# A change to a kernel

A Trainium2 kernel in raw Bass. Each change is traced through the code before it is run; then its result is given, and at the end why.

## The inputs

From the reference program:

~~~python
kernel_name = 'mk_adj_resnorm_d4_adj_r2_0cf339'
~~~

The reference program's inputs, by name, type and shape:

~~~text
x: float32 [32, 256, 128]
adj: float32 [256, 256]
L0_gnn_W1: float32 [256, 128]
L0_gnn_b1: float32 [256]
L0_gnn_g1: float32 [256]
L0_gnn_be1: float32 [256]
L0_gnn_W2: float32 [128, 256]
L0_gnn_b2: float32 [128]
L0_gnn_g2: float32 [128]
L0_gnn_be2: float32 [128]
L1_gnn_W_lin: float32 [128, 128]
L1_gnn_W_val: float32 [128, 128]
L1_gnn_a: float32 [4, 32]
L1_gnn_W_out: float32 [128, 128]
L1_gnn_src: int32 [256]
L1_gnn_dst: int32 [256]
L2_gnn_W1: float32 [128, 256]
L2_gnn_W2: float32 [256, 512]
L2_gnn_W3: float32 [512, 128]
L3_gnn_W: float32 [128, 128]
L3_gnn_a: float32 [256, 1]
~~~

## The kernel

This version passes the check below. Parts that the changes do not touch are left out, as marked.

~~~python
from contextlib import ExitStack
import concourse.bass as bass
from concourse import mybir
F32 = mybir.dt.float32
F32R = mybir.dt.float32r
I32 = mybir.dt.int32
ALU = mybir.AluOpType
ACT = mybir.ActivationFunctionType
AX_X = mybir.AxisListType.X
P = 128
B, N, D = 32, 256, 128
T = N // P
E = 256
# ... lines 14 to 16 left out
H0 = 256
H2A, H2B = 256, 512
GA, GB = H2A // P, H2B // P
Q = B // 2
IT = Q // 2
W = 2 * N
# ... lines 23 to 27 left out
def build(nc, x, adj, adj_t, w1_t, w2_t, bn_cols, wv_t, wq_t, a_head, wo_t, src,
          dst, edge_cols, l2w1, l2w2, l2w3, l3w, l3a, l3w_t, out):
    ctx = ExitStack()
    with ctx:
        def sb(name, shape, dt=F32, scope=ctx):
            return scope.enter_context(nc.sbuf_tensor(name, shape, dt))
        def sem(name):
            return ctx.enter_context(nc.semaphore(name))
        def hilo(name, shape, scope=ctx):
            return sb(name + "_hi", shape, F32R, scope), sb(name + "_lo", shape, F32R, scope)
# ... lines 38 to 45 stand in the diff
                scope = ctx if k == len(makers) - 1 else ExitStack()
                made.append(make(scope))
                if scope is not ctx:
                    scope.close()
            return made
        ident = sb("ident", [P, P])
        ones = sb("ones", [P, P])
        iota_row = sb("iota_row", [P, N])
        iota_col = sb("iota_col", [P, T])
        adjs, wv_lo = in_turn(lambda c: sb("adjs", [P, 2, T, N], scope=c), lambda c: sb("wv_lo", [P, 2, ET, 2, D], F32R, c))
        adj_sb, adjt_sb = adjs[:, 0], adjs[:, 1]
        a_hat, wv_hi = in_turn(lambda c: hilo("a_hat", [P, T, N], c), lambda c: sb("wv_hi", [P, 2, ET, 2, D], F32R, c))
        wgt = hilo("wgt", [P, T, N])
        mask = sb("mask", [P, T, N])
# ... lines 60 to 66 stand in the diff
        l2w1_s = hilo("l2w1_s", [P, H2A])
        l2w2_raw, xt3 = in_turn(lambda c: sb("l2w2_raw", [P, GA, H2B], scope=c), lambda c: sb("xt3", [P, 2, W], scope=c))
        l2w2_s = hilo("l2w2_s", [P, GA, H2B])
        l2w3_s = sb("l2w3_s", [P, GB, D])
        l3w_s = sb("l3w_s", [P, D])
        l3wt_s = sb("l3wt_s", [P, D])
        l3a_s = sb("l3a_s", [P, 2])
# ... lines 74 to 87 stand in the diff
        scope_x.close()
        keep_x = sb("keep_x", [P, Q, W])
        xn = keep_x[:].rearrange("p q (t j d) -> p q t j d", t=T, j=2)
        oraw = keep_x
        s_adj, s_small, s_edge, s_wts = sem("in_adj"), sem("in_small"), sem("in_edge"), sem("in_weights")
        pz = sem("constants")
        dc, pc = sem("setup_chain_vector"), sem("setup_chain_pool")
        deg_ready, deg_done, deg_root, a_hat_ready = sem("deg_ready"), sem("deg_done"), sem("deg_root"), sem("a_hat_ready")
        keys_compared, ranks_ready = sem("keys_compared"), sem("ranks_ready")
        edges_ranked, edges_sorted, sorted_out = sem("edges_ranked"), sem("edges_sorted"), sem("sorted_out")
        sel_ready, adj_dst_done, adj_dst_out = sem("sel_ready"), sem("adj_dst_done"), sem("adj_dst_out")
# ... lines 99 to 116 left out
        def wait_apart(eng, own, signal, value):
            if not isinstance(value, int):
                value = eng.snap(value)
            eng.wait_ge(own, 1)
            eng.wait_ge(signal, value)
# ... lines 122 to 124 left out
        class LayerNorm:
            def __init__(self, tag):
                names = ("added", "stats", "mean", "var", "rstd", "done")
                self.added, self.stats, self.mean, self.var, self.rstd, self.done = (sem(f"ln{tag}_{k}") for k in names)
# ... lines 129 to 132 left out
        ln0, ln1, ln2, ln3 = (LayerNorm(k) for k in range(4))
        def ln_stats(dve, y, p, ln):
            wait_apart(dve, dc, ln.added, 2 * p + 2)
            for s in range(2):
                for k in range(4):
                    i = dve.bn_stats(ln.st[:, s, k, :], y(s, k // 2, k % 2))
            i.then_inc(ln.stats, 2)
            wait_apart(dve, dc, ln.stats, 2 * p + 2)
            for s in range(2):
                for k in range(4):
                    i = dve.bn_aggr(ln.ag[:, s, k, :], ln.st[:, s, k, :])
            i.then_inc(ln.mean, 1)
        def ln_var_eps(dve, p, ln):
            dve.wait_ge(ln.mean, p + 1)
            dve.tensor_scalar(ln.v[:].rearrange("p s k -> p (s k)"), ln.ag[:].rearrange("p s k c -> p (s k) c")[:, :, 1],
                              LN_EPS, None, ALU.add).then_inc(ln.var, 1)
        def ln_power(pool, p, ln):
            pool.wait_ge(ln.var, p + 1)
            pool.tensor_tensor(ln.r[:].rearrange("p s k -> p (s k)"), ln.v[:].rearrange("p s k -> p (s k)"), mhalf[:],
                               ALU.pow).then_inc(ln.rstd, 1)
        def ln_root(act, p, ln):
            act.wait_ge(ln.mean, p + 1)
            act.activation(ln.v[:].rearrange("p s k -> p (s k)"), ln.ag[:].rearrange("p s k c -> p (s k) c")[:, :, 1],
                           ACT.Sqrt, bias=eps[:]).then_inc(ln.var, 1)
        def ln_rstd(dve, p, ln):
            dve.wait_ge(ln.var, p + 1)
            dve.reciprocal(ln.r[:], ln.v[:]).then_inc(ln.rstd, 1)
        def ln_apply(dve, y, dst_of, p, s, ln):
            dve.wait_ge(ln.rstd, p + 1)
            for k in range(4):
                i = dve.tensor_scalar(dst_of(k // 2, k % 2), y(s, k // 2, k % 2), ln.ag[:, s, k, 0:1],
                                      ln.r[:, s, k:k + 1], ALU.subtract, ALU.mult)
            i.then_inc(ln.done, 1)
        def three(pe, o, lhs, rhs, start, stop):
# ... lines 167 to 176 stand in the diff
        sm_exp, sm_t1, sm_t2 = sem("softmax_exp"), sem("scores_turned"), sem("attn_turned")
        wv_ready, wv_hi_ok, wv_lo_ok, y1_done, y1_out, o1_done = sem("wv_ready"), sem("wv_hi_ok"), sem("wv_lo_ok"), sem("y1_done"), sem("y1_out"), sem("o1_done")
        xs_hi, xs_lo = sem("xs_hi"), sem("xs_lo")
# ... lines 180 to 188 left out
        exr_done, ext_hi_ok, ext_lo_ok = sem("ex_turned"), sem("ext_hi_ok"), sem("ext_lo_ok")
        x3_hi_ok, x3_lo_ok = sem("x3_hi_ok"), sem("x3_lo_ok")
        ax_done, ax_out, o3_done, r_step = sem("ax_done"), sem("ax_out"), sem("o3_done"), sem("r_step")
# ... lines 192 to 199 stand in the diff
        edge_f = sb("edge_f", [P, 2, E], scope=setup1)
        key_row = sb("key_row", [P, E], scope=setup1)
        less = sb("less", [P, ET, E], scope=setup1)
        ecol_bc = sb("ecol_bc", [P, 2, ET, P], scope=setup1)
        degm = sb("degm", [P, T, N], scope=setup1)
        dinv_bc = sb("dinv_bc", [P, N], scope=setup1)
        root_bc = sb("root_bc", [P, N], scope=setup1)
        at1 = sb("at1", [P, T, N], scope=setup1)
        setup1.close()
        late1 = ExitStack()
        y1t = sb("y1t", [P, 2, W], scope=late1)
        ext_hi = sb("ext_hi", [P, 2, 2, 2, N], F32R, late1)
# ... lines 212 to 219 stand in the diff
        sorted_bc = sb("sorted_bc", [P, 2, E], scope=setup2)
        ssrc = sb("ssrc", [P, T, E], scope=setup2)
        sdst = sb("sdst", [P, T, E], scope=setup2)
        prod = sb("prod", [P, T, E], scope=setup2)
        diff = sb("diff", [P, 2, E], scope=setup2)
        sq = sb("sq", [P, T, N], scope=setup2)
# ... lines 226 to 242 left out
        ri = sb("ri", [P, 2, 4])
        scope0 = ExitStack()
        hraw = sb("hraw", [P, H0 // P, Q, W], scope=scope0)
# ... lines 246 to 252 stand in the diff
        SMALL = 4
        HALF = P // 2
        SM_STEPS, SM_EXP, SM_RESULT = 10, 5, 9
        block = ctx.enter_context(nc.Block())
        @block.sync
        def _(sp):
            sp.dma_start(adj_sb, adj.rearrange("(t p) m -> p t m", p=P)).then_inc(s_adj, 16)
            sp.dma_start(adjt_sb, adj_t.rearrange("(t p) m -> p t m", p=P)).then_inc(s_adj, 16)
            def load_x(s, q, to):
                sp.dma_start(xin[:, s, 0, :, :], x_nat[:, 0, bass.ds(2 * q, 2), :]).then_inc(to[s], 16)
                sp.dma_start(xin[:, s, 1, :, :], x_nat[:, 1, bass.ds(2 * q, 2), :]).then_inc(to[s], 16)
# ... lines 264 to 266 left out
            sp.dma_start(w2t[:], w2_t.rearrange("(k p) o -> p k o", p=P)).then_inc(s_small, 16)
# ... lines 268 to 276 left out
            sp.wait_ge(x0_lo, Q)
            load_x(0, 0, x_in2)
            load_x(1, 1, x_in2)
            with sp.Fori(1, IT) as p:
                for s in range(2):
                    sp.wait_ge(ln0.added, 2 * p + s - 1)
                    load_x(s, 2 * p + s, x_in2)
            with sp.Fori(0, IT) as p:
                for s in range(2):
                    sp.wait_ge(ln3.done, 2 * p + s + 1)
# ... lines 287 to 291 left out
        def _(pool):
# ... lines 293 to 297 left out
            pool.memset(ident[:], 0.0).then_inc(pz, 1)
            pool.memset(ones[:], 1.0).then_inc(pz, 1)
            pool.memset(eps[:], LN_EPS).then_inc(pz, 1)
            pool.wait_ge(pz, 3)
            pool.affine_select(out=ident[:], in_=ident[:], compare_op=ALU.not_equal, fill=1.0, base=0,
                               pattern=[[-1, P]], channel_multiplier=1).then_inc(pz, 1)
            pool.memset(head_a[:], 0.0).then_inc(pz, 1)
            pool.iota(iota_row[:], pattern=[[1, N]], base=0, channel_multiplier=0,
                      allow_small_or_imprecise_dtypes=True).then_inc(pz, 1)
            pool.iota(iota_col[:], pattern=[[P, T]], base=0, channel_multiplier=1,
                      allow_small_or_imprecise_dtypes=True).then_inc(pz, 1)
            pool.memset(log_eps[:], LOG_EPS).then_inc(pz, 1)
            pool.memset(mhalf[:], -0.5).then_inc(pz, 1)
            pool.wait_ge(pz, 9)
# ... lines 312 to 318 stand in the diff
            pool.wait_ge(s_edge, 48)
            pool.tensor_copy(edge_f[:], edge_i[:])
            link(pool.tensor_copy(ecol_f[:], ecol_i[:]))
            pool.tensor_scalar(key_row[:], edge_f[:, 0, :], float(E), None, ALU.mult)
            link(pool.tensor_scalar(key_col[:], ecol_f[:, 0, :], float(E), None, ALU.mult))
            pool.tensor_tensor(key_row[:], key_row[:], iota_row[:, 0:E], ALU.add)
# ... lines 325 to 329 left out
            for t in range(ET):
                i = pool.tensor_scalar(perm[:, t, :], iota_row[:, 0:E], rank[:, t:t + 1], None, ALU.is_equal)
            for k in range(2):
                for t in range(ET):
# ... lines 334 to 340 stand in the diff
            for hl, raw in pairs:
                i = pool.tensor_tensor(hl[1][:], raw, hl[0][:], ALU.subtract)
            i.then_inc(weights_split, 1)
# ... lines 344 to 347 left out
            pool.tensor_tensor(wgt[1][:], sq[:], wgt[0][:], ALU.subtract).then_inc(wgt_ready, 1)
            pool.wait_ge(sorted_out, 1)
            for t in range(T):
                pool.tensor_scalar(ssrc[:, t, :], sorted_bc[:, 0, :], iota_col[:, t:t + 1], None, ALU.is_equal)
                pool.tensor_scalar(sdst[:, t, :], sorted_bc[:, 1, :], iota_col[:, t:t + 1], None, ALU.is_equal)
# ... lines 353 to 360 stand in the diff
            pool.tensor_scalar(reset[:], same[:], 1.0, BIG, ALU.subtract, ALU.mult)
# ... lines 362 to 373 stand in the diff
                v = vall[:, :, bass.ds(2 * q, 2), :].rearrange("p t j (h c) -> p t (j h) c", c=DH)
                w = wv[:, s].rearrange("p t j (h c) -> p t (j h) c", c=DH)
                for t in range(ET):
# ... lines 377 to 379 left out
            def split_x(p, s, first):
                q = 2 * p + s
                pool.wait_ge(ln1.done, q + 1)
                if not first:
                    pool.wait_ge(pt_done, q - 1)
                pool.tensor_copy(xs[0][:, s], xn[:, q]).then_inc(xs_hi, 1)
                wait_apart(pool, pz, xs_hi, q + 1)
                pool.tensor_tensor(xs[1][:, s], xn[:, q], xs[0][:, s], ALU.subtract).then_inc(xs_lo, 1)
            def take_x3(p, first):
                for s in range(2):
                    q = 2 * p + s
                    pool.wait_ge(ln2.done, q + 1)
                    if not first:
                        pool.wait_ge(t3_done, q - 1)
                    pool.tensor_copy(x3[:, s], xn[:, q]).then_inc(x3_ready, 1)
            def split_x3(p, first):
                for s in range(2):
                    q = 2 * p + s
                    if not first:
                        wait_apart(pool, pz, ax_done, q - 1)
                    pool.tensor_copy(x3_hi[:, s], xn[:, q]).then_inc(x3_hi_ok, 1)
                    wait_apart(pool, pz, x3_hi_ok, q + 1)
                    pool.tensor_tensor(x3_lo[:, s], xn[:, q], x3_hi[:, s], ALU.subtract).then_inc(x3_lo_ok, 1)
            def step(p, two_ahead=True, ahead=True, behind=True, two_behind=True):
# ... lines 404 to 414 left out
                if two_behind:
                    ln_power(pool, p - 2, ln3)
                if ahead:
                    split_x(p + 1, 1, False)
                if behind:
                    split_x3(p - 1, not two_behind)
            pool.wait_ge(ve_out, Q // 2)
# ... lines 422 to 428 stand in the diff
            for s in range(2):
                split_x(0, s, True)
            step(0, behind=False, two_behind=False)
            step(1, two_behind=False)
            pool.wait_ge(ve_out, Q)
# ... lines 434 to 444 left out
        def _(dve):
            steps = [0]
            def link(ins):
                steps[0] += 1
                ins.then_inc(dc, 1)
                dve.wait_ge(dc, steps[0])
            dve.wait_ge(pz, 4)
# ... lines 452 to 481 left out
            dve.tensor_tensor(a_hat[1][:], at1[:], a_hat[0][:], ALU.subtract).then_inc(a_hat_ready, 1)
            def x0_low(p):
                for s in range(2):
                    dve.wait_ge(x0_hi, 2 * p + s + 1)
                    dve.tensor_tensor(x0[1][:, s], xin[:, s], x0[0][:, s], ALU.subtract).then_inc(x0_lo, 1)
            def agg_low(p):
                for s in range(2):
                    dve.wait_ge(agg_hi, 2 * p + s + 1)
                    dve.tensor_tensor(aggt[1][:, s, :], bank(s)[:, 0, :], aggt[0][:, s, :], ALU.subtract).then_inc(agg_lo, 1)
            def h_stats(p):
                for s in range(2):
                    q = 2 * p + s
                    wait_apart(dve, dc, h_out, q + 1)
# ... lines 495 to 500 left out
            dve.tensor_reduce(rank[:], less[:], AX_X, ALU.add).then_inc(ranks_ready, 1)
# ... lines 502 to 509 left out
            dve.wait_ge(h_stat, Q)
# ... lines 511 to 530 left out
            with dve.Fori(0, IT) as p:
                for s in range(2):
                    q = 2 * p + s
                    dve.wait_ge(o_done, q + 1)
                    dve.tensor_copy(oraw[:, q, :], bank(s)[:, 0, :]).then_inc(o_out, 1)
                    wait_apart(dve, dc, o_out, q + 1)
                    dve.bn_stats(bst2[:, q, :], oraw[:, q, :]).then_inc(o_stat, 1)
# ... lines 538 to 580 stand in the diff
                ins.then_inc(sm, 1)
                dve.wait_ge(sm, ss[0])
            score, fwd, top, expo = (sc[0:HALF, k, :] for k in range(4))
            rev = slice(None, None, -1)
            def take_scores(half):
                dve.wait_ge(e_done, (half + 1) * Q // 2)
                sm_link(dve.tensor_copy(esb[:, half], bank(7)[:, 0, 0:2 * P].rearrange(
                    "p (t c) -> p t c", t=ET)[:, :, half * HALF:(half + 1) * HALF]))
            def maxima(half):
                dve.wait_ge(sm_t1, half + 1)
                dve.wait_ge(log_ready, 1)
                sm_link(dve.tensor_tensor(score, bank(6)[0:HALF, 0, 0:E], log_a[0:HALF], ALU.add))
                sm_link(dve.tensor_tensor_scan(fwd, reset[0:HALF, 0, :], score, -BIG, ALU.add, ALU.max))
                sm_link(dve.tensor_tensor_scan(top[:, rev], reset[0:HALF, 1, rev], fwd[:, rev], -BIG, ALU.add, ALU.max))
                sm_link(dve.tensor_tensor(score, score, top, ALU.subtract))
            def normalize(half):
                dve.wait_ge(sm_exp, half + 1)
                sm_link(dve.tensor_tensor_scan(fwd, same[0:HALF, 0, :], expo, 0.0, ALU.mult, ALU.add))
                sm_link(dve.tensor_tensor_scan(top[:, rev], reset[0:HALF, 1, rev], fwd[:, rev], -BIG, ALU.add, ALU.max))
                sm_link(dve.reciprocal(fwd, top))
                sm_link(dve.tensor_tensor(score, expo, fwd, ALU.mult))
            def take_attention(half):
# ... lines 603 to 645 stand in the diff
            def h1_low(p, s):
                dve.wait_ge(h1_hi, 2 * p + s + 1)
                dve.scalar_tensor_tensor(out=h1[1][:, s].rearrange("p j t f -> p (j t f)"),
                                         in0=bank(2 * s, 2).rearrange("p k c -> p (k c)"), scalar=0.0,
                                         in1=h1[0][:, s].rearrange("p j t f -> p (j t f)"),
                                         op0=ALU.max, op1=ALU.subtract).then_inc(h1_lo, 1)
            def qt_low(p, s):
                dve.wait_ge(qt_hi, 2 * p + s + 1)
                dve.tensor_tensor(qt[1][:, s], bank(2 * s, 2), qt[0][:, s], ALU.subtract).then_inc(qt_lo, 1)
            def s3_low(p, s):
                dve.wait_ge(s3_hi, 2 * p + s + 1)
                dve.tensor_tensor(s3[1][:, s], bank(s)[:, 0, :].rearrange("p (t j d) -> p t j d", t=T, j=2),
                                  s3[0][:, s], ALU.subtract).then_inc(s3_lo, 1)
            def scores3(p):
# ... lines 660 to 670 left out
                dve.tensor_tensor(zm[:, 0], m3[:], s1c[:], ALU.add).then_inc(m_step, 1)
# ... lines 672 to 681 left out
            def turned_low(p, slots=(0, 1)):
                for s in slots:
                    dve.wait_ge(ext_hi_ok, 2 * p + s + 1)
                    dve.tensor_tensor(ext_lo[:, s].rearrange("p j t n -> p (j t n)"),
                                      bank(2 * s, 2).rearrange("p k c -> p (k c)"),
                                      ext_hi[:, s].rearrange("p j t n -> p (j t n)"), ALU.subtract).then_inc(ext_lo_ok, 1)
            def weights3(p, first):
                if not first:
                    dve.wait_ge(ln3.added, 2 * p)
                dve.wait_ge(ex_ready, 2 * p + 2)
                dve.reciprocal(ri[:], rs[:]).then_inc(r_step, 1)
            def sum3(p, first):
                dve.wait_ge(r_step, p + 1)
                for s in range(2):
# ... lines 696 to 705 left out
                    i.then_inc(ln3.added, 1)
            def last_sum(s, t, j):
                return ob[:, s, t, j, :]
            def step(p, two_ahead=True, ahead=True, behind=True, two_behind=True, beside=None):
# ... lines 710 to 744 left out
                for s in range(2):
                    add(p, s, o2_done, 2 + s, ln2)
            def norm3(p):
                for s in range(2):
                    ln_apply(dve, last_sum, lambda t, j: last_sum(s, t, j), p, s, ln3)
            def layer2_first(p):
# ... lines 751 to 757 stand in the diff
            maxima(1)
            both_low(1)
            normalize(1)
            step(0, behind=False, two_behind=False, beside=take_attention)
# ... lines 762 to 785 left out
        def _(act):
            def x0_high(p):
                for s in range(2):
                    act.wait_ge(x_in[s], 32 * (p + 1))
                    act.activation(x0[0][:, s], xin[:, s], ACT.Copy).then_inc(x0_hi, 1)
            def agg_high(p):
                for s in range(2):
                    act.wait_ge(agg_done, 2 * p + s + 1)
                    act.activation(aggt[0][:, s, :], bank(s)[:, 0, :], ACT.Copy).then_inc(agg_hi, 1)
            def h_raw(p):
                for s in range(2):
                    q = 2 * p + s
                    act.wait_ge(h_done, q + 1)
                    act.activation(hraw[:, :, q, :], bank(2 + 2 * s, 2), ACT.Copy).then_inc(h_out, 1)
# ... lines 800 to 812 left out
            act.activation(sorted_col[:], bank(7)[:, 0, 0:ET], ACT.Copy).then_inc(sorted_out, 1)
# ... lines 814 to 823 left out
            act.activation(adj_dst[:], bank(6)[:, 0, :].rearrange("p (t e) -> p t e", t=T), ACT.Copy).then_inc(adj_dst_out, 1)
            bn_sqrt(slice(2, 3), 2)
            act.wait_ge(bn2_ready, 1)
            def bn_out(p, first):
                for s in range(2):
                    q = 2 * p + s
# ... lines 830 to 859 stand in the diff
                act.wait_ge(sm, half * SM_STEPS + SM_EXP)
                act.activation(sc[0:HALF, 3, :], sc[0:HALF, 0, :], ACT.Exp).then_inc(sm_exp, 1)
            def weighted_high(p, s, first):
                act.wait_ge(wv_ready, 2 * p + s + 1)
                if not first:
                    act.wait_ge(y1_done, 2 * p + s - 1)
                act.activation(wv_hi[:, s], wv[:, s], ACT.Copy).then_inc(wv_hi_ok, 1)
# ... lines 867 to 894 stand in the diff
            def pt_high(p, s):
                act.wait_ge(pt_done, 2 * p + s + 1)
                act.activation(pt[0][:, s, :], bank(4 + s)[:, 0, :], ACT.Copy).then_inc(pt_hi, 1)
# ... lines 898 to 901 left out
            def qt_high(p, s):
                act.wait_ge(qt_done, 2 * p + s + 1)
                act.activation(qt[0][:, s], bank(2 * s, 2), ACT.Copy).then_inc(qt_hi, 1)
# ... lines 905 to 907 left out
            def s3_high(p, s):
                act.wait_ge(s3_done, 2 * p + s + 1)
                act.activation(s3[0][:, s], bank(s)[:, 0, :].rearrange("p (t j d) -> p t j d", t=T, j=2),
                               ACT.Copy).then_inc(s3_hi, 1)
            def turned3(p):
                for s in range(2):
                    act.wait_ge(t3_done, 2 * p + s + 1)
                    act.activation(xt3[:, s, :], bank(4 + s)[:, 0, :], ACT.Copy).then_inc(xt3_out, 1)
# ... lines 916 to 929 left out
            def turned_exps(p, s):
                act.wait_ge(exr_done, 2 * p + s + 1)
                act.activation(ext_hi[:, s].rearrange("p j t n -> p (j t n)"),
                               bank(2 * s, 2).rearrange("p k c -> p (k c)"), ACT.Copy).then_inc(ext_hi_ok, 1)
            def attended(p, s):
                act.wait_ge(ax_done, 2 * p + s + 1)
                act.activation(axt[:, s, :], bank(2 * s)[:, 0, :], ACT.Copy).then_inc(ax_out, 1)
# ... lines 937 to 984 left out
        def _(pe):
# ... lines 986 to 1038 left out
            pe.wait_ge(sel_ready, 1)
# ... lines 1040 to 1045 left out
            pe.wait_ge(o_out, Q)
            def turn_out(p, first):
                for s in range(2):
# ... lines 1049 to 1095 stand in the diff
                    q = 2 * p + s
                    pe.wait_ge(l_ready, q + 1)
                    for e in range(ET):
                        for j in range(2):
                            i = pe.matmul(bank(7)[:, 0, bass.ds(e * P + HEADS * (2 * q + j), HEADS)],
# ... lines 1101 to 1116 stand in the diff
                for t in range(ET):
                    i = pe.transpose(bank(6)[0:HALF, 0, t * P:(t + 1) * P], esb[:, half, t, :], ident[:])
                i.then_inc(sm_t1, 1)
            def turn_attention(half):
                pe.wait_ge(sm, half * SM_STEPS + SM_RESULT)
                for t in range(ET):
# ... lines 1123 to 1140 stand in the diff
                    for n, (e, h) in enumerate((e, h) for e in range(ET) for h in (wv_hi, wv_lo)):
                        i = pe.matmul(bank(psum_bank)[:, 0, j * N:(j + 1) * N], h[:, s, e, j, :], sel_src_t[:, e, :],
                                      start=(n == 0), stop=(n == 3))
                i.then_inc(y1_done, 1)
# ... lines 1145 to 1236 left out
            def step(p, first=False, ahead=True, behind=True, two_behind=True, beside=None):
# ... lines 1238 to 1245 left out
                for s in range(2):
                    if ahead:
                        attend1(p + 1, s, 6 + s)
                    if not first:
                        if s == 0:
                            pe.wait_ge(s3_lo, 2 * p)
                        else:
                            pe.wait_ge(ln2.added, 2 * p)
# ... lines 1254 to 1258 left out
                for s in range(2):
# ... lines 1260 to 1262 left out
                    if s == 0 and ahead:
                        pe.wait_ge(ln1.added, 2 * (p + 2))
# ... lines 1265 to 1281 left out
                if two_behind:
                    pe.wait_ge(ln3.added, 2 * (p - 1))
                narrow(p, 1)
                if behind:
                    for s in range(2):
                        scores3(p - 1, s)
# ... lines 1288 to 1300 stand in the diff
            def last_attention(half):
                turn_attention(half)
                pe.wait_ge(sm, 2 * SM_STEPS)
            step(0, first=True, behind=False, two_behind=False, beside=last_attention)
# ... lines 1305 to 1309 left out
            pe.wait_ge(ln2.added, Q)
            pe.wait_ge(tm_done, Q - 2)
# ... lines 1312 to 1321 left out
            pe.wait_ge(ln3.added, Q - 2)
# ... lines 1323 to 1352 left out
~~~

## The check

Each version is built for the chip and then run in the instruction-level simulator with its race detector on. The run must end, and the outputs must be finite and agree with the reference within bounds. A version can fail by a data race, a semaphore race, a deadlock, NaN or inf, wrong values, a read of memory that it has not written, or a refusal by the build. The simulator fills memory that was never written with NaN and refuses most reads of bytes that still belong to an earlier tile.

## Change 1, to the kernel above

~~~diff
--- before.py
+++ after.py
@@ -38,8 +38,8 @@
         psum = ctx.enter_context(nc.psum_tensor("psum", [P, 8, 512], F32))
         def bank(k, n=1):
             return psum[:, k:k + n, :]
-        def vq_bank(s):
-            return bank(2 + 2 * s, 2).rearrange("p t (j c) -> p t j c", j=2)
+        def gathered_bank(s):
+            return bank(2 + 2 * s, 2)
         def in_turn(*makers):
             made = []
             for k, make in enumerate(makers):
@@ -60,7 +60,7 @@
         w1_raw, attn_t = in_turn(lambda c: sb("w1_raw", [P, H0], scope=c), lambda c: sb("attn_t", [P, ET, P], scope=c))
         x3_hi, (w1t, w2t, wvq) = in_turn(
             lambda c: sb("x3_hi", [P, 2, T, 2, D], F32R, c),
-            lambda c: (hilo("w1t", [P, H0], c), sb("w2t", [P, H0 // P, D], scope=c), hilo("wvq", [P, 2 * D], c)))
+            lambda c: (hilo("w1t", [P, H0], c), sb("w2t", [P, H0 // P, D], scope=c), sb("wvq", [P, 2, D], scope=c)))
         wot = sb("wot", [P, D])
         head_a = sb("head_a", [P, HEADS])
         l2w1_raw, esb = in_turn(lambda c: sb("l2w1_raw", [P, H2A], scope=c), lambda c: sb("esb", [P, 2, ET, P // 2], scope=c))
@@ -74,14 +74,11 @@
         wa = sb("wa", [P, 2])
         wa2_bc = sb("wa2_bc", [P, P])
         bnp = sb("bnp", [P, 9])
-        ext_lo, (sel_sum, sel_dst, reset, same) = in_turn(
+        ext_lo, (sel, reset, same) = in_turn(
             lambda c: sb("ext_lo", [P, 2, 2, 2, N], F32R, c),
-            lambda c: (sb("sel_sum", [P, T, E], F32R, c), sb("sel_dst", [P, T, E], F32R, c),
+            lambda c: (sb("sel", [P, T, 2, E], F32R, c),
                        sb("reset", [P, 2, E], scope=c), sb("same", [P, 2, E], scope=c)))
         sel_src_t = sb("sel_src_t", [P, ET, N], F32R)
-        scope_v = ExitStack()
-        wvq_raw = sb("wvq_raw", [P, 2, D], scope=scope_v)
-        scope_v.close()
         log_a = sb("log_a", [P, E])
         scope_x = ExitStack()
         x0 = hilo("x0", [P, 2, T, 2, D], scope_x)
@@ -167,10 +164,10 @@
             pe.matmul(o, lhs[0], rhs[0], start=start, stop=False)
             pe.matmul(o, lhs[0], rhs[1], start=False, stop=False)
             return pe.matmul(o, lhs[1], rhs[0], start=False, stop=stop)
-        bnt_ready, t1_done, x1_kept = sem("bnt_ready"), sem("t1_done"), sem("x1_kept")
-        t2_done, xt_hi, xt_lo = sem("t2_done"), sem("xt_hi"), sem("xt_lo")
-        vq_done, vq_hi_ok, vq_lo_ok = sem("vq_done"), sem("vq_hi"), sem("vq_lo")
-        g_done, z_ready, l_ready, e_done = sem("g_done"), sem("z_ready"), sem("l_ready"), sem("e_done")
+        bnt_ready, t1_done = sem("bnt_ready"), sem("t1_done")
+        x1_hi, x1_lo = sem("x1_hi"), sem("x1_lo")
+        g_done, g_out, e_done = sem("g_done"), sem("g_out"), sem("e_done")
+        z_done, z_ready, l_ready = sem("z_done"), sem("z_ready"), sem("l_ready")
         ve_done, ve_out = sem("ve_done"), sem("ve_out")
         x_in2 = [sem("x_again0"), sem("x_again1")]
         sm = sem("softmax_chain")
@@ -192,8 +189,8 @@
         stored = [sem("stored0"), sem("stored1")]
         x_nat = x.rearrange("b (t n) d -> n t b d", n=P)
         out_nat = out.rearrange("b (t n) d -> n t b d", n=P)
-        aggt, xt, pt, s3 = in_turn(lambda c: hilo("aggt", [P, 2, W], c), lambda c: hilo("xt", [P, 2, W], c),
-                                   lambda c: hilo("pt", [P, 2, W], c), lambda c: hilo("s3", [P, 2, T, 2, D], c))
+        aggt, pt, s3 = in_turn(lambda c: hilo("aggt", [P, 2, W], c),
+                               lambda c: hilo("pt", [P, 2, W], c), lambda c: hilo("s3", [P, 2, T, 2, D], c))
         x3_lo, l1 = in_turn(lambda c: sb("x3_lo", [P, 2, T, 2, D], F32R, c), lambda c: sb("l1", [P, 2, W], scope=c))
         setup1 = ExitStack()
         edge_i = sb("edge_i", [P, 2, E], I32, scope=setup1)
@@ -212,8 +209,7 @@
         axt = sb("axt", [P, 2, W], scope=late1)
         late1.close()
         bnt = sb("bnt", [P, 2, W])
-        y0 = sb("y0", [P, 2, T, 2, D])
-        x1r = sb("x1r", [P, 2, T, 2, D])
+        x1s = hilo("x1s", [P, 2, T, 2, D])
         z1 = sb("z1", [P, 2, W])
         setup2 = ExitStack()
         perm = sb("perm", [P, ET, E], scope=setup2)
@@ -246,7 +242,7 @@
         scope0.close()
         vall = sb("vall", [P, ET, B, D])
         scope3 = ExitStack()
-        vq = hilo("vq", [P, 2, T, 2, 2 * D], scope3)
+        g1 = sb("g1", [P, 2, 2, 2, E], scope=scope3)
         scope3.close()
         qt = hilo("qt", [P, 2, GA, W])
         h1, h2 = in_turn(lambda c: hilo("h1", [P, 2, 2, T, H2A], c), lambda c: sb("h2", [P, 2, GB, W], scope=c))
@@ -312,7 +308,7 @@
             for h in range(HEADS):
                 pool.dma_start(head_a[h * DH:(h + 1) * DH, h:h + 1],
                                a_head[h * DH:(h + 1) * DH, :]).then_inc(s_wts, 16)
-            for to, frm in ((wvq_raw[:, 0, :], wv_t), (wvq_raw[:, 1, :], wq_t), (wot[:], wo_t),
+            for to, frm in ((wvq[:, 0, :], wv_t), (wvq[:, 1, :], wq_t), (wot[:], wo_t),
                             (l2w1_raw[:], l2w1), (l2w2_raw[:], l2w2.rearrange("(k p) g -> p k g", p=P)),
                             (l2w3_s[:], l2w3.rearrange("(k p) g -> p k g", p=P)), (l3w_s[:], l3w), (l3wt_s[:], l3w_t)):
                 pool.dma_start(to, frm).then_inc(s_wts, 16)
@@ -334,7 +330,7 @@
                     i = pool.tensor_scalar(ecol_bc[:, k, t, :], ones[:], ecol_f[:, k, t:t + 1], None, ALU.mult)
             i.then_inc(edges_ranked, 1)
             pool.wait_ge(s_wts, 16 * 12)
-            pairs = ((wvq, wvq_raw[:].rearrange("p a b -> p (a b)")), (l2w1_s, l2w1_raw[:]), (l2w2_s, l2w2_raw[:]))
+            pairs = ((l2w1_s, l2w1_raw[:]), (l2w2_s, l2w2_raw[:]))
             for hl, raw in pairs:
                 i = pool.tensor_copy(hl[0][:], raw)
             link(i)
@@ -353,8 +349,8 @@
             for t in range(ET):
                 pool.tensor_scalar(sel_src_t[:, t, :], iota_row[:], sorted_col[:, t:t + 1], None, ALU.is_equal)
             link(pool.memset(diff[:], 1.0))
-            pool.tensor_tensor(sel_sum[:], ssrc[:], sdst[:], ALU.add)
-            pool.tensor_copy(sel_dst[:], sdst[:]).then_inc(sel_ready, 1)
+            pool.tensor_tensor(sel[:, :, 0, :], ssrc[:], sdst[:], ALU.add)
+            pool.tensor_copy(sel[:, :, 1, :], sdst[:]).then_inc(sel_ready, 1)
             pool.tensor_tensor(diff[:, 0, 1:E], sorted_bc[:, 0, 1:E], sorted_bc[:, 0, 0:E - 1], ALU.subtract)
             link(pool.tensor_tensor(diff[:, 1, 0:E - 1], sorted_bc[:, 0, 1:E], sorted_bc[:, 0, 0:E - 1], ALU.subtract))
             link(pool.tensor_scalar(same[:], diff[:], 0.0, None, ALU.is_equal))
@@ -362,12 +358,22 @@
             pool.tensor_scalar(wa2_bc[:], ones[:], wa[:, 1:2], None, ALU.mult).then_inc(wa2_ready, 1)
             pool.wait_ge(adj_dst_out, 1)
             pool.tensor_tensor(prod[:], adj_dst[:], ssrc[:], ALU.mult).then_inc(picked, 1)
-            def keep_x1(p):
-                for s in range(2):
-                    pool.wait_ge(ln0.done, 2 * p + s + 1)
-                    pool.tensor_copy(xn[:, 2 * p + s], x1r[:, s]).then_inc(x1_kept, 1)
-            with pool.Fori(0, IT - 1) as p:
-                keep_x1(p)
+            def split_x1(p, first):
+                for s in range(2):
+                    q = 2 * p + s
+                    pool.wait_ge(ln0.done, q + 1)
+                    if not first:
+                        pool.wait_ge(g_done, q - 1)
+                    pool.tensor_copy(x1s[0][:, s], xn[:, q]).then_inc(x1_hi, 1)
+                    wait_apart(pool, pz, x1_hi, q + 1)
+                    pool.tensor_tensor(x1s[1][:, s], xn[:, q], x1s[0][:, s], ALU.subtract).then_inc(x1_lo, 1)
+            ln_power(pool, 0, ln0)
+            split_x1(0, True)
+            with pool.Fori(1, IT - 1) as p:
+                ln_power(pool, p, ln0)
+                split_x1(p, False)
+            ln_power(pool, IT - 1, ln0)
+            split_x1(IT - 1, False)
             def weigh(s, q, first):
                 if not first:
                     pool.wait_ge(wv_lo_ok, q - 1)
@@ -422,7 +428,6 @@
             pool.wait_ge(sm, SM_STEPS)
             for s in range(2):
                 weigh(s, s, True)
-            keep_x1(IT - 1)
             for s in range(2):
                 weigh(s, 2 + s, False)
             ln_power(pool, 0, ln1)
@@ -538,43 +543,30 @@
             dve.wait_ge(o_stat, Q)
             coefficients(slice(2, 3), [bst2[:].rearrange("p q c -> p (q c)")],
                          bnp[:, 6:7], bnp[:, 7:8], bnp[:, 8:9], 2).then_inc(bn2_ready, 1)
-            def y0_of(s, t, j):
-                return y0[:, s, t, j, :]
+            def row(p):
+                return lambda s, t, j: xn[:, 2 * p + s, t, j, :]
+            def variance(p, ln, first):
+                if not first:
+                    wait_apart(dve, dc, ln.done, 2 * p)
+                ln_stats(dve, row(p), p, ln)
+                ln_var_eps(dve, p, ln)
+            def apply(p, ln):
+                for s in range(2):
+                    ln_apply(dve, row(p), lambda t, j: row(p)(s, t, j), p, s, ln)
             def sum0(p):
                 for s in range(2):
                     q = 2 * p + s
                     dve.wait_ge(t1_done, q + 1)
                     dve.wait_ge(x_in2[s], 32 * (p + 1))
-                    dve.tensor_tensor(y0[:, s], bank(s)[:, 0, :].rearrange("p (t j d) -> p t j d", t=T, j=2),
+                    dve.tensor_tensor(xn[:, q], bank(s)[:, 0, :].rearrange("p (t j d) -> p t j d", t=T, j=2),
                                       xin[:, s], ALU.add).then_inc(ln0.added, 1)
-                ln_stats(dve, y0_of, p, ln0)
-            def norm0(p, first):
-                ln_rstd(dve, p, ln0)
-                for s in range(2):
-                    if not first:
-                        dve.wait_ge(x1_kept, 2 * p + s - 1)
-                        dve.wait_ge(t2_done, 2 * p + s - 1)
-                    ln_apply(dve, y0_of, lambda t, j: x1r[:, s, t, j, :], p, s, ln0)
-            def x1_low(p):
-                for s in range(2):
-                    q = 2 * p + s
-                    dve.wait_ge(xt_hi, q + 1)
-                    dve.tensor_tensor(xt[1][:, s, :], bank(s)[:, 0, :], xt[0][:, s, :], ALU.subtract).then_inc(xt_lo, 1)
-            def vq_low(p):
-                for s in range(2):
-                    q = 2 * p + s
-                    dve.wait_ge(vq_hi_ok, q + 1)
-                    dve.tensor_tensor(vq[1][:, s], vq_bank(s), vq[0][:, s], ALU.subtract).then_inc(vq_lo_ok, 1)
             def leaky(p):
                 for s in range(2):
-                    q = 2 * p + s
-                    dve.wait_ge(z_ready, q + 1)
+                    dve.wait_ge(z_ready, 2 * p + s + 1)
                     dve.scalar_tensor_tensor(out=l1[:, s, :], in0=z1[:, s, :], scalar=SLOPE, in1=z1[:, s, :],
                                              op0=ALU.mult, op1=ALU.max).then_inc(l_ready, 1)
             dve.wait_ge(o_done, Q)
             sum0(0)
-            norm0(0, True)
-            x1_low(0)
             ss = [0]
             def sm_link(ins):
                 ss[0] += 1
@@ -603,43 +595,41 @@
                 dve.wait_ge(sm_t2, half + 1)
                 sm_link(dve.tensor_copy(attn_t[:, :, half * HALF:(half + 1) * HALF],
                                         bank(6)[:, 0, 0:ET * HALF].rearrange("p (t c) -> p t c", t=ET)))
-            def body(p, between=None, after=None):
+            def body(p, first=False, behind=True):
+                variance(p, ln0, first)
+                if behind:
+                    leaky(p - 2)
                 sum0(p + 1)
-                vq_low(p)
-                if between:
-                    between(0)
-                norm0(p + 1, False)
-                leaky(p)
-                x1_low(p + 1)
-                if after:
-                    after(0)
-            with dve.Fori(0, IT // 2) as p:
+                apply(p, ln0)
+            body(0, True, behind=False)
+            body(1, behind=False)
+            with dve.Fori(2, IT // 2 + 2) as p:
                 body(p)
-            body(IT // 2, take_scores, maxima)
-            body(IT // 2 + 1, normalize, take_attention)
+            take_scores(0)
+            variance(IT - 2, ln0, False)
+            leaky(IT - 4)
+            sum0(IT - 1)
+            maxima(0)
+            apply(IT - 2, ln0)
+            normalize(0)
+            variance(IT - 1, ln0, False)
+            leaky(IT - 3)
+            take_attention(0)
+            apply(IT - 1, ln0)
+            leaky(IT - 2)
             def weighted_low(p, s):
                 dve.wait_ge(wv_hi_ok, 2 * p + s + 1)
                 dve.tensor_tensor(wv_lo[:, s], wv[:, s], wv_hi[:, s], ALU.subtract).then_inc(wv_lo_ok, 1)
             def both_low(p):
                 for s in range(2):
                     weighted_low(p, s)
-            body(IT // 2 + 2, both_low)
-            vq_low(IT - 1)
-            def row(p):
-                return lambda s, t, j: xn[:, 2 * p + s, t, j, :]
+            both_low(0)
+            leaky(IT - 1)
             def add(p, s, done, psum_bank, ln):
                 q = 2 * p + s
                 dve.wait_ge(done, q + 1)
                 dve.tensor_tensor(xn[:, q], bank(psum_bank)[:, 0, :].rearrange("p (t j d) -> p t j d", t=T, j=2), xn[:, q],
                                   ALU.add).then_inc(ln.added, 1)
-            def variance(p, ln, first):
-                if not first:
-                    wait_apart(dve, dc, ln.done, 2 * p)
-                ln_stats(dve, row(p), p, ln)
-                ln_var_eps(dve, p, ln)
-            def apply(p, ln):
-                for s in range(2):
-                    ln_apply(dve, row(p), lambda t, j: row(p)(s, t, j), p, s, ln)
             def pt_low(p, s):
                 dve.wait_ge(pt_hi, 2 * p + s + 1)
                 dve.tensor_tensor(pt[1][:, s, :], bank(4 + s)[:, 0, :], pt[0][:, s, :], ALU.subtract).then_inc(pt_lo, 1)
@@ -751,7 +741,6 @@
                 return isinstance(p, int) and p == 2
             for s in range(2):
                 add(0, s, o1_done, s, ln1)
-            leaky(IT - 1)
             variance(0, ln1, True)
             take_scores(1)
             apply(0, ln1)
@@ -830,30 +819,21 @@
                     if not first:
                         act.wait_ge(t1_done, q - 1)
                     act.activation(bnt[:, s, :], oraw[:, q, :], ACT.Identity, bias=bco[:, 3, 2:3], scale=bco[:, 2, 2:3]).then_inc(bnt_ready, 1)
-            def x1_high(p):
-                for s in range(2):
-                    q = 2 * p + s
-                    act.wait_ge(t2_done, q + 1)
-                    act.activation(xt[0][:, s, :], bank(s)[:, 0, :], ACT.Copy).then_inc(xt_hi, 1)
-            def vq_high(p):
-                for s in range(2):
-                    q = 2 * p + s
-                    act.wait_ge(vq_done, q + 1)
-                    act.activation(vq[0][:, s], vq_bank(s), ACT.Copy).then_inc(vq_hi_ok, 1)
             def gathered(p):
                 for s in range(2):
-                    q = 2 * p + s
-                    act.wait_ge(g_done, q + 1)
+                    act.wait_ge(g_done, 2 * p + s + 1)
+                    act.activation(g1[:, s].rearrange("p j k e -> p j (k e)"), gathered_bank(s), ACT.Copy).then_inc(g_out, 1)
+            def projected(p):
+                for s in range(2):
+                    q = 2 * p + s
+                    act.wait_ge(z_done, q + 1)
                     act.activation(z1[:, s, :], bank(2 + 2 * s)[:, 0, :], ACT.Copy).then_inc(z_ready, 1)
-                for s in range(2):
-                    q = 2 * p + s
                     act.wait_ge(ve_done, q + 1)
                     act.activation(vall[:, :, bass.ds(2 * q, 2), :],
                                    bank(3 + 2 * s)[:, 0, :].rearrange("p (t j d) -> p t j d", t=ET, j=2), ACT.Copy).then_inc(ve_out, 1)
-            bn_out(0, True)
-            ln_root(act, 0, ln0)
-            bn_out(1, False)
-            x1_high(0)
+            act.preload_act_table_set("natural_log_exp_and_others")
+            for p in range(3):
+                bn_out(p, p == 0)
             act.wait_ge(a_edge_done, 1)
             act.activation(log_a[:], bank(6)[:, 0, 0:E], ACT.Ln, bias=log_eps[:]).then_inc(log_ready, 1)
             def softmax_exp(half):
@@ -867,28 +847,20 @@
             def y1_turned(p, s, psum_bank):
                 act.wait_ge(y1_done, 2 * p + s + 1)
                 act.activation(y1t[:, s, :], bank(psum_bank)[:, 0, :], ACT.Copy).then_inc(y1_out, 1)
-            with act.Fori(0, IT // 2 + 1) as p:
-                vq_high(p)
-                ln_root(act, p + 1, ln0)
+            with act.Fori(0, IT - 3) as p:
                 gathered(p)
-                x1_high(p + 1)
-                bn_out(p + 2, False)
+                bn_out(p + 3, False)
+                projected(p)
+            gathered(IT - 3)
+            projected(IT - 3)
             softmax_exp(0)
-            vq_high(IT - 3)
-            ln_root(act, IT - 2, ln0)
-            gathered(IT - 3)
-            x1_high(IT - 2)
-            bn_out(IT - 1, False)
-            vq_high(IT - 2)
+            for p in range(IT - 2, IT):
+                gathered(p)
+                projected(p)
             for s in range(2):
                 weighted_high(0, s, True)
-            ln_root(act, IT - 1, ln0)
-            gathered(IT - 2)
-            x1_high(IT - 1)
-            y1_turned(0, 0, 6)
-            vq_high(IT - 1)
-            y1_turned(0, 1, 6)
-            gathered(IT - 1)
+            for s in range(2):
+                y1_turned(0, s, 6)
             for s in range(2):
                 weighted_high(1, s, False)
             softmax_exp(1)
@@ -1049,47 +1021,33 @@
                     q = 2 * p + s
                     pe.wait_ge(bnt_ready, q + 1)
                     if not first:
-                        pe.wait_ge(xt_lo, q - 1)
+                        pe.wait_ge(ln0.added, q - 1)
                     for t in range(T):
                         for j in range(2):
                             k = 2 * t + j
                             i = pe.transpose(bank(s)[:, 0, k * P:(k + 1) * P], bnt[:, s, j * N + t * P:j * N + (t + 1) * P], ident[:])
                     i.then_inc(t1_done, 1)
-            def turn_x1(p):
-                for s in range(2):
-                    q = 2 * p + s
-                    pe.wait_ge(ln0.done, q + 1)
-                    for j in range(2):
-                        for t in range(T):
-                            k = 2 * j + t
-                            i = pe.transpose(bank(s)[:, 0, k * P:(k + 1) * P], x1r[:, s, t, j, :], ident[:])
-                    i.then_inc(t2_done, 1)
-            def project(p, first):
-                for s in range(2):
-                    q = 2 * p + s
-                    pe.wait_ge(xt_lo, q + 1)
+            def gather(p, first):
+                for s in range(2):
+                    q = 2 * p + s
+                    pe.wait_ge(x1_lo, q + 1)
                     if not first:
                         pe.wait_ge(z_ready, q - 1)
                         pe.wait_ge(ve_out, q - 1)
-                    for t in range(T):
-                        for j in range(2):
-                            c = j * N + t * P
-                            i = three(pe, vq_bank(s)[:, t, j, :], [h[:, s, c:c + P] for h in xt], [h[:] for h in wvq], True, True)
-                    i.then_inc(vq_done, 1)
-            def gather(p):
-                for s in range(2):
-                    q = 2 * p + s
-                    pe.wait_ge(vq_lo_ok, q + 1)
                     for j in range(2):
                         for n, (t, h) in enumerate((t, h) for t in range(T) for h in range(2)):
-                            i = pe.matmul(bank(2 + 2 * s)[:, 0, j * E:(j + 1) * E], vq[h][:, s, t, j, D:2 * D], sel_sum[:, t, :],
-                                          start=(n == 0), stop=(n == 3))
+                            i = pe.matmul(gathered_bank(s)[:, j, :], x1s[h][:, s, t, j, :],
+                                          sel[:, t].rearrange("p k e -> p (k e)"), start=(n == 0), stop=(n == 3))
                     i.then_inc(g_done, 1)
-                for s in range(2):
+            def project(p):
+                for s in range(2):
+                    pe.wait_ge(g_out, 2 * p + s + 1)
+                    pe.matmul(bank(2 + 2 * s)[:, 0, :], wvq[:, 1, :], g1[:, s, :, 0, :], start=True, stop=True).then_inc(z_done, 1)
                     for e in range(ET):
-                        for n, (t, h) in enumerate((t, h) for t in range(T) for h in range(2)):
-                            i = pe.matmul(bank(3 + 2 * s)[:, 0, e * 2 * D:(e + 1) * 2 * D], sel_dst[:, t, e * P:(e + 1) * P],
-                                          vq[h][:, s, t, :, 0:D], start=(n == 0), stop=(n == 3))
+                        for j in range(2):
+                            k = 2 * e + j
+                            i = pe.matmul(bank(3 + 2 * s)[:, 0, k * D:(k + 1) * D], g1[:, s, j, 1, e * P:(e + 1) * P],
+                                          wvq[:, 0, :], start=True, stop=True)
                     i.then_inc(ve_done, 1)
             def score(p):
                 for s in range(2):
@@ -1101,16 +1059,14 @@
                                           l1[:, s, j * E + e * P:j * E + (e + 1) * P], head_a[:], start=True, stop=True)
                     i.then_inc(e_done, 1)
             turn_out(0, True)
-            turn_x1(0)
             turn_out(1, False)
             pe.wait_ge(picked, 1)
             for t in range(T):
                 i = pe.matmul(bank(6)[:, 0, 0:E], ones[:], prod[:, t, :], start=(t == 0), stop=(t == T - 1))
             i.then_inc(a_edge_done, 1)
-            project(0, True)
-            gather(0)
-            turn_x1(1)
-            score(0)
+            turn_out(2, False)
+            gather(0, True)
+            project(0)
             def turn_scores(half):
                 pe.wait_ge(sm, half * SM_STEPS + 1)
                 pe.wait_ge(log_ready, 1)
@@ -1123,18 +1079,20 @@
                     i = pe.transpose(bank(6)[:, 0, t * HALF:(t + 1) * HALF], sc[0:HALF, 0, t * P:(t + 1) * P],
                                      ident[0:HALF, 0:HALF])
                 i.then_inc(sm_t2, 1)
-            def body(p, beside=None):
-                turn_out(p + 1, False)
-                project(p, False)
-                gather(p)
+            def body(p, beside=None, ahead=True):
+                if ahead:
+                    turn_out(p + 2, False)
+                gather(p, False)
                 if beside:
                     beside(0)
-                turn_x1(p + 1)
-                score(p)
-            with pe.Fori(1, IT // 2) as p:
+                score(p - 1)
+                project(p)
+            with pe.Fori(1, IT - 3) as p:
                 body(p)
-            body(IT // 2, turn_scores)
-            body(IT // 2 + 1, turn_attention)
+            body(IT - 3, turn_scores)
+            body(IT - 2, ahead=False)
+            turn_attention(0)
+            body(IT - 1, ahead=False)
             def attend1(p, s, psum_bank):
                 pe.wait_ge(wv_lo_ok, 2 * p + s + 1)
                 for j in range(2):
@@ -1288,13 +1246,12 @@
                 for s in range(2):
                     mix_out(p, s)
             pe.wait_ge(sm, SM_STEPS)
-            body(IT // 2 + 2, lambda _: attend1(0, 0, 6))
-            project(IT - 1, False)
+            attend1(0, 0, 6)
+            score(IT - 1)
+            pe.wait_ge(ln0.added, Q)
             output1(0, 0, 0)
             attend1(0, 1, 6)
-            gather(IT - 1)
             output1(0, 1, 1)
-            score(IT - 1)
             pe.wait_ge(ve_out, Q)
             pe.wait_ge(wgt_ready, 1)
             turn_scores(1)
~~~

### Trace

1. The diff, hunk by hunk.
- `vq_bank` becomes `gathered_bank(s)` = banks 2,3 or 4,5.
- `wvq` becomes F32 [P,2,D]; `sel_sum`/`sel_dst` become `sel` [P,T,2,E]; `wvq_raw` goes.
- Semaphores: `x1_hi`, `x1_lo`, `g_out`, `z_done` come in; `x1_kept`, `t2_done`, `xt_*`, `vq_*` go.
- `xt` leaves the `aggt` chain; `y0`, `x1r` become `x1s` hi/lo; `vq` becomes `g1` in `scope3`.
- Pool: DMA straight to `wvq`, two split pairs, `sel` writes, `split_x1` with `ln_power(ln0)`; late `keep_x1` removed.
- DVE: `sum0` writes `xn`; new `body` order; softmax pieces between bodies; `leaky(IT-1)` moves up.
- ACT: `gathered`, `projected`, table preload, new loop.
- PE: `turn_x1` removed, `gather` before `project`, `score(p-1)` between, new tail.

2. Space and overlays. `x3_hi` is 2·2·2·128·4 = 4096 B. Its partners are now 1024+1024+1024+1024 = 4096 B, so the pair fits and `wvq` lies under `x3_hi`. `sel` 4096 + `reset` 2048 + `same` 2048 = 8192 B, equal to `ext_lo`. `x1s` is 8192 B, as `y0`+`x1r` were. `g1` is 2·2·2·256·4 = 8192 B, half of `vq`, and lies under `qt_hi`. Nothing grows.

3. Does an overlay overwrite live data? `x3_hi` is written after `ln2.done`, whose chain includes PE work behind `pe.wait_ge(ve_out, Q)`; all `wvq` reads precede that. `qt_hi` follows `qt_done`, also behind the last project. `late1` puts `y1t` on `bnt`, `ext_hi` on `x1s` and `axt` on `z1`. `y1t` is first written after `y1_done`, and ACT has already waited `g_done` 16, which follows the last `turn_out`. `ext_hi` and `axt` belong to layer 3. Closed for what is printed; tensors over `setup2` are left out.

4. `xn` and `oraw` are both `keep_x`. Does `sum0` overwrite raw data still needed? `bn_out` reads `oraw[:, q, :]`, increments `bnt_ready`; PE transposes and increments `t1_done`; `sum0` waits `t1_done, q + 1`. Statistics were finished under `o_stat, Q`. Row q has no other reader. `dve.wait_ge(t1_done, q + 1)` closes it.

5. Operands and values. Gather: lhsT `x1s[h][:, s, t, j, :]` [128 nodes, 128 d], rhs `sel[:, t]` flattened to 512, out one bank; both F32R; four matmuls with start only at n=0, one group per bank. Result is x1ᵀ·sel, features by (k e). ACT copies [P,2,512] into `g1[:, s]` as j,(k e). Project: `wvq[:, 1, :]` against `g1[:, s, :, 0, :]` (2×256 = 512 columns) gives queries by (j e), as `score` indexes `j * E + e * P`. Values: edge block as lhsT, `wvq[:, 0, :]` as rhs, column k = 2e+j, matching `"p (t j d)"`. The four starts in bank 3+2s are single-matmul groups, so cleared bits, which the Trainium skill's PSUM page warns about, harm nothing. Projection commutes with edge summation, so the algebra holds. The old removed code also used a 3-D rhs with a flat output; here the element counts are 512 and 512.

6. Who writes `wvq`? The pool DMA counts in `s_wts`; pool waits 16·12 before `split_x1`. PE reads `wvq` after `g_out`, hence after `g_done` and `x1_lo` from pool. Ordered. `sel` is written under `sel_ready`, waited by PE earlier. Lines 1040 to 1045 are left out; whether they name an old tensor cannot be seen.

7. PSUM banks. For q=2: gather waits `z_ready` 1 and `ve_out` 1, so banks 2 and 3 of q=0 were evacuated. `project` overwrites both only after `g_out`. ACT reads bank 2 while PE writes bank 3: different banks. Banks 0/1: `turn_out` for q=2 waits `ln0.added` 1; the tail adds `ln0.added, Q` before `output1`. Bank 7: could `score(4)` write while `take_scores(0)` reads? PE runs `turn_scores(0)` first, waiting `sm` 1, which the copy increments. Closed.

8. SBUF reuse in the loop.
- `x1s`: pool waits `g_done, q - 1`; q=2 needs 1, the gather of q=0. The low half waits its own `x1_hi`.
- `g1`: `gathered` for q waits `g_done`; that gather waited `ve_out, q - 1`, so earlier value and query matmuls ended.
- `l1`: `leaky` has no wait on `e_done`. It needs `z_ready` for p, so `z_done`, and PE issues `score(p - 1)` before `project(p)`. The Trainium skill's TensorE page states matmuls complete in program order. Ordered.
- `z1`: `z_done` of p follows `score(p-1)`, which waited `l_ready` for both slots. Ordered.

9. LayerNorm 0 on pool. `ln_power` p waits `var` p+1 and increments `rstd`; `apply(p)` waits it. The next `variance` waits `ln.done` 2p, so `ag`, `v`, `r` are free. Pool calls p=0, 1..6, 7: eight. DVE: `body` 0, 1, 2..5, then 6 and 7: eight. `sum0`: 0, then 1..6, then 7. `added` ends at 16. `mhalf` was set before `pz` 9.

10. Startup deadlock? ACT runs `bn_out` 0,1,2; the third waits `t1_done` 3 and 4 from `turn_out(1)`, which needs `added` 1 and 2 from `sum0(0)`. PE then does the edge sum and `turn_out(2)`, needing `added` 3 and 4 from DVE `body(0)`'s `sum0(1)`, before `apply(0)`. `gather(0)` needs `apply(0)` and pool. Progress holds.

11. Middle trip, PE p=3: `turn_out(5)` needs `bn_out(5)`, in ACT trip 2 after `gathered(2)`; `gather(3)` needs `projected(2)`, same trip, and pool `split_x1(3)`, which needs gather 2. `score(2)` needs `leaky(2)`, in DVE body 4 after `variance(4)`; `sum0(4)` needs `turn_out(4)` and its load of x. `apply(3)` needs pool power 3, behind split 2, which needs gather 1. No cycle.

12. Tail. PE loop gives scores 0..3, so `e_done` 8; `leaky(3)` is in DVE body 5. Then `take_scores(0)`, sm 1. PE `body(5)`: `turn_out(7)`, `gather(5)`, `turn_scores`, `score(4)`, which needs `leaky(4)`, next on DVE. `maxima` gives sm 5. ACT reaches `softmax_exp(0)` after `projected(5)`, whose project follows `score(4)` on PE and waits `g_out` from `gathered(5)`. `normalize` gives 9. PE `body(6)` needs `apply(6)` and `leaky(5)`, both before `take_attention`. `turn_attention` at 9, then sm 10. `apply(7)`, `leaky(6)` feed `body(7)`. Pool finishes split 7, passes `ve_out` 8 and sm 10, and weighs. ACT `weighted_high(0)` follows `projected(7)`; DVE `both_low(0)`, then `leaky(7)`, feed PE `attend1(0, 0, 6)` and `score(IT-1)`. `weigh` of 2,3 needs `wv_lo_ok` 1,2: met. `y1_turned` 0 frees bank 6 before the second attend, provided `output1` (left out) waits `y1_out`. Closed as printed.

13. `xn` updated by `add(0, ...)` while pool still reads x1? It waits `o1_done`, behind PE's `gather(7)` and so `x1_lo` 16. `act.preload_act_table_set` names a set holding both exp and ln; the Trainium skill does not say how the builder takes such a call, and the printed lines show no conflict.

14. Weighing up: no fault found. The riskiest new access is the unwaited `l1` write in `leaky`, closed by `score(p - 1)` preceding `project(p)` on PE. Remaining doubt lies in left-out lines and the preload call. The forecast is a pass.

Verdict before the run: it passes the check (chance of passing: 85 in 100).

### Result

The version passed the check. It also gave the right result on a Trainium2 chip.

## Why change 1 passed

A near version failed with a data race:

~~~text
RaceCondition: Single-core race (core 0)
WRITE(ecol_bc) without proper synchronization with prior op WRITE(perm) which is Pool instruction #35, but this WRITE is only synchronized with Pool instructions through #34.
Prior Instruction I-229 :  PL TensorScalarPtr wait:S[ranks_ready]>=1 out=[dt.float32@perm_set:[[512, 128], [1, 256]]] in=[dt.float32@iota_row_set:[[256, 128], [1, 256]], dt.float32@rank_set:[[2, 128], [1, 1]]] op0=AluOpType.is_equal reverse0=False op1=AluOpType.bypass reverse1=False apply_transpose=False is_tensor_scalar_addr=False is_scalar_tensor_tensor=False is_tensor_tensor_scan=False negate_second_output=False 
[cut]
~~~

From that version to this one:

~~~diff
--- before.py
+++ after.py
@@ -210,4 +210,5 @@
         late1.close()
         bnt = sb("bnt", [P, 2, W])
+        x1s = hilo("x1s", [P, 2, T, 2, D])
         z1 = sb("z1", [P, 2, W])
         setup2 = ExitStack()
@@ -242,5 +243,4 @@
         vall = sb("vall", [P, ET, B, D])
         scope3 = ExitStack()
-        x1s = hilo("x1s", [P, 2, T, 2, D], scope3)
         g1 = sb("g1", [P, 2, 2, 2, E], scope=scope3)
         scope3.close()
~~~

The easiest place to break is the SBUF overlay. `late1.close()` returns the space to where `setup1` began, so `bnt`, `x1s` and `z1` stand over the setup tensors, and `perm` comes after them. By the printed shapes, counting from that start, `setup1` holds 15360 B and `ecol_bc` covers 7168 to 9216. `bnt` 4096 + `x1s` 8192 + `z1` 4096 puts `perm` at 16384, above all of `setup1`. The line `x1s = hilo("x1s", [P, 2, T, 2, D])` before `setup2` keeps it there. In the kernel before the change, `y0` and `x1r` gave the same 8192 B.

The near version placed `x1s` in `scope3`, so `perm` began at 8192. Its first block, 8192 to 9216, met the upper half of `ecol_bc`. The message names exactly WRITE(ecol_bc) after WRITE(perm); its `out` shows no offset, so #35 is likely the `t` = 0 write. Pool writes `perm` and then `ecol_bc` with no wait between. Even in order, the second write would destroy part of `perm` before the sort uses it (not run).

The deciding rule, that live ranges sharing bytes must be ordered and not overlap in time, comes from the code's scopes and the message. The new loop is kept right by semaphore waits, and for `l1` by `score(p - 1)` preceding `project(p)`.

The trace in hindsight. The forecast was right. Steps 4 to 8 closed the new semaphore loop, and step 8 closed the unwaited `l1` write. Step 2 did count that `x1s` is 8192 B, "as `y0`+`x1r` were", but drew no placement from it. Step 3 compared `late1` with `bnt`, `x1s` and `z1` and stopped at "tensors over `setup2` are left out"; it never set `perm` at 16384 against the 15360 B end of `setup1`, though those sizes are printed. Step 6 rested on unseen lines for old tensor names, step 12 on the unseen `output1`, and step 13 on an unknown preload call; the pass settles all three for this build, and the chip run gave the right result.

To carry over. When a change removes or moves a buffer that stands between two overlaid scopes, add up the offsets of every later tensor and check each against the earlier scope's tensors still in use, not only the moved buffer's own bytes.
